# A change to a kernel

A Trainium2 kernel in raw Bass. Each change is traced through the code before it is run; then its result is given, and at the end why.

## The inputs

The reference program's inputs, by name, type and shape:

~~~text
L0_attn_x: float32 [2, 512, 256]
L0_attn_qkv_w: float32 [3072, 256]
L0_attn_qkv_b: float32 [3072]
L0_attn_out_w: float32 [256, 2048]
L0_attn_out_b: float32 [256]
L0_attn_sinks: float32 [32]
L0_ffn_ln1_w: float32 [256]
L0_ffn_wq: float32 [256, 2048]
L0_ffn_wk: float32 [256, 512]
L0_ffn_wv: float32 [256, 512]
L0_ffn_wo: float32 [2048, 256]
L0_ffn_ln2_w: float32 [256]
L0_ffn_gate_w: float32 [256, 8]
L0_ffn_w1: float32 [8, 256, 1024]
L0_ffn_w2: float32 [8, 1024, 256]
L0_ffn_w3: float32 [8, 256, 1024]
L0_c: float32 [2, 256]
L0_wmod: float32 [256, 1536]
~~~

## The kernel

This version passes the check below. Parts that the changes do not touch are left out, as marked.

~~~python
from contextlib import ExitStack
import concourse.bass as bass
from concourse import mybir
F32 = mybir.dt.float32
F32R = mybir.dt.float32r
U32 = mybir.dt.uint32
I32 = mybir.dt.int32
ALU = mybir.AluOpType
ACT = mybir.ActivationFunctionType
P = 128
BATCH, SEQ, D = 2, 512, 256
NT = BATCH * SEQ // P
TB = SEQ // P
KC = D // P
HD = 64
HALF = HD // 2
NKV, QM = 8, 4
HQ = QM * HD
QKV = HQ + 2 * HD
# ... lines 20 to 55 left out
    for first, part in ((0, 2), (3, 3), (9, 4), (12, 5)):
# ... lines 57 to 74 left out
ITEM, HIGH, PAIR, OUT = {}, {}, {}, []
def count_items():
# ... lines 77 to 80 left out
    high = 0
    for p, item in enumerate(every):
        ITEM[item] = p + 1
        high += by_scalar(item)
        HIGH[item] = high
# ... lines 86 to 91 left out
def turns(u):
    return 0 <= u < NU and ahead(u) is not None and ahead(u)[2] == 1 and ahead(u)[:2] in TURN
def build(nc, x, w_attn, wo_attn, b_attn, outb, sinks, w_ffn, wo_ffn, ln1, ln2, gate, w_moe,
          cT, wmod, rope_cos, rope_sin, mask_win, mask_causal, ident, expert_ids, before, xg, yg, out):
    qd = nc.dram_tensor("qd", (2, P, 4, SEQ), F32, kind="Internal").ap()
    kd = nc.dram_tensor("kd", (2, P, 4, SEQ), F32, kind="Internal").ap()
    ctx = ExitStack()
    with ctx:
        def sb(name, shape, dt=F32):
            return ctx.enter_context(nc.sbuf_tensor(name, shape, dt))
        of_attention = ExitStack()
        def sb_att(name, shape, dt=F32):
# ... lines 104 to 110 stand in the diff
        ln1_b = sb("ln1_b", [P, D])
        ln2_b = sb("ln2_b", [P, D])
        ids = sb("ids", [P, NE])
        modb = sb("modb", [P, BATCH, NMOD])
        xN = sb("xN", [P, NT, D])
# ... lines 116 to 120 left out
        ones = sb("ones", [P, P])
        cS = sb("cS", [P, KC * BATCH])
        cE = sb("cE", [P, KC * BATCH])
# ... lines 124 to 126 left out
        stats = sb("stats", [P, NT, 6])
        mv = sb("mv", [P, NT, 2])
        vare = sb("vare", [P, NT])
        ssq = sb("ssq", [P, NT])
        sd = sb("sd", [P, NT])
        rs = sb("rs", [P, NT])
        graw = sb("graw", [P, KC, NE])
        gw = sb("gw", [P, KC, 2 * NE], F32R)
        pick = sb_att("pick", [P, P], F32R)
        biasv = sb_att("biasv", [P, NKV * HD], F32R)
        bq = sb_att("bq", [P, 2, NKV])
        bk = sb_att("bk", [P, 2, 2])
        mcau = sb_att("mcau", [P, SEQ])
# ... lines 140 to 147 left out
        wqraw = sb_att("wqraw", [P, KC, HQ])
        wkvraw = sb_att("wkvraw", [P, KC, 4 * HD])
        woraw = sb_att("woraw", [P, 2 * D])
        wqh = sb_att("wqh", [P, 2, KC, HQ], F32R)
        wql = sb_att("wql", [P, 2, KC, HQ], F32R)
        wkvh = sb_att("wkvh", [P, 2, KC, 4 * HD], F32R)
        wkvl = sb_att("wkvl", [P, 2, KC, 4 * HD], F32R)
# ... lines 155 to 159 left out
        tmp = sb_att("tmp", [P, 4, SEQ])
        vpad = sb_att("vpad", [P, 2, 2, TB, 9 * HD], F32R)
# ... lines 162 to 164 left out
        rdenx = sb_att("rdenx", [P, QM * HD])
# ... lines 166 to 169 left out
        biasraw = oS[0:33, :, :].rearrange("p c n -> p (c n)")
# ... lines 171 to 173 left out
        costok = tmp[:, 0, 0:TB * HD].rearrange("p (t d) -> p t d", t=TB)
        sintok = tmp[:, 1, 0:TB * HD].rearrange("p (t d) -> p t d", t=TB)
# ... lines 176 to 203 left out
        slots = sb("slots", [P, 2 * NT], U32)
        slots_out = sb("slots_out", [P, 2 * NT], U32)
        order = sb("order", [P, 2, NT])
        share = sb("share", [P, 2, NT])
        above = sb("above", [P, NE, NT])
        slotf = sb("slotf", [P, NT, NE])
        junk = sb("junk", [P, 1])
        base_i = sb("base_i", [P, NE + 1], I32)
        last_i = sb("last_i", [P, 1], I32)
        wgt_hi = [sb(f"wgt_hi{i}", [P, EW], F32R) for i in range(2)]
        wgt_lo = [sb(f"wgt_lo{i}", [P, EW], F32R) for i in range(2)]
        fh, fl = (wgt_lo[1][:, i * NT * D:(i + 1) * NT * D].rearrange("p (t d) -> p t d", t=NT) for i in range(2))
        sel = wgt_hi[1][:, 0:NT * TP].rearrange("p (t n) -> p t n", t=NT)
# ... lines 217 to 247 left out
        turned = [psX[0], psX[1], psS[1], psO]
        first_banks = [psP, psO, psX[0], psX[1]]
# ... lines 250 to 258 stand in the diff
        ld_wq = sem("ld_wq")
        ld_wkv = sem("ld_wkv")
# ... lines 261 to 274 left out
        st_xg = sem("st_xg")
        st_y = sem("st_y")
# ... lines 277 to 282 stand in the diff
        v_stat = sem("v_stat")
        v_aggr = sem("v_aggr")
# ... lines 285 to 287 left out
        v_pj = sem("v_pj")
# ... lines 289 to 301 left out
        a_ec = sem("a_ec")
        a_root = sem("a_root")
        a_rt = sem("a_rt")
        a_bias = sem("a_bias")
# ... lines 306 to 324 left out
        r_sum = sem("r_sum")
# ... lines 326 to 387 left out
        def _(sp):
            def load_wq(g):
                wait(sp, g_wq, g)
                w = (w_attn if g < NG // 2 else w_ffn)[g % NKV].rearrange("p (k c) -> p k c", k=KC)
                for k in range(KC):
                    for r in range(2):
                        dst = wqraw[:, k, r * P:(r + 1) * P]
                        if g < NG // 2:
                            src = w[:, k, 0:HQ].rearrange("p (h r d) -> p h r d", h=QM, r=2)[:, :, r, :]
                            dst = dst.rearrange("p (h d) -> p h d", h=QM)
                        else:
                            src = w[:, k, r * P:(r + 1) * P]
                        sp.dma_start(dst, src).then_inc(ld_wq, 16)
            def load_wkv(quad, which):
                wait(sp, g_wkv, 2 * quad + which)
                four = (w_attn if quad < NQUAD // 2 else w_ffn)[4 * (quad % 2):4 * (quad % 2) + 4]
                for k in range(KC):
                    at = k * QKV + HQ + which * HD
                    for r in range(2):
                        src = four[:, :, at + r * HALF:at + (r + 1) * HALF].rearrange("g p d -> p g d")
                        if which == 0 and quad < NQUAD // 2:
                            dst = wkvraw[:, k, r * P:(r + 1) * P].rearrange("p (g d) -> p g d", g=4)
                        else:
                            dst = wkvraw[:, k, :].rearrange("p (g r d) -> p g r d", g=4, r=2)[:, :, r, :]
                        sp.dma_start(dst, src).then_inc(ld_wkv, 16)
            def load_wo(g):
                wait(sp, g_wo, g)
                sp.dma_start(woraw[:, :], (wo_attn if g < NG // 2 else wo_ffn)[g % NKV]).then_inc(ld_wo, 16)
            def store_q(g):
                if g < NG // 2:
                    sp.wait_ge(g_pl, 2 * TURN["q", g])
                else:
                    sp.wait_ge(v_pj, ITEM["q", g, 1])
                wait(sp, ld_q, 64 * (g - 1))
                sp.dma_start(qd[g % 2], st[:, :, :, :].bitcast(F32).rearrange("p c r n -> p (c r) n")).then_inc(st_out, 16)
            def place_q(g):
# ... lines 424 to 433 left out
                else:
                    for c in range(2):
                        for r in range(2):
                            dst = qE[64 * c:64 * c + 64, slot, :, :].rearrange("p (i r) n -> p i r n", r=2)[:, :, r, :]
                            sp.dma_start(dst.bitcast(F32), qd[slot, 64 * r:64 * r + 64, 2 * c:2 * c + 2, :]).then_inc(ld_q, 16)
            def store_k(quad):
# ... lines 440 to 446 left out
                else:
                    sp.wait_ge(v_pj, ITEM["k", quad, 1])
                wait(sp, ld_kt, 64 * min(4 * (quad - 1), NG // 2) + 32 * max(4 * (quad - 1) - NG // 2, 0))
                sp.dma_start(kd[slot], st[:, :, :, :].bitcast(F32).rearrange("p c r n -> p (c r) n")).then_inc(st_out, 16)
            def place_k(g):
# ... lines 452 to 458 left out
                src = kd[quad % 2].rearrange("p (c r) n -> p c r n", c=2)
                if g < NG // 2:
                    for b in range(4):
                        sp.dma_start(kT[32 * b:32 * b + 32, g % 2, :, :].bitcast(F32),
                                     src[32 * i:32 * i + 32, :, b % 2, :]).then_inc(ld_kt, 16)
                else:
                    m, r = divmod(i, 2)
                    for b in range(2):
                        sp.dma_start(kT[64 * b:64 * b + 64, g % 2, :, :].bitcast(F32),
                                     src[64 * r:64 * r + 64, :, m, :]).then_inc(ld_kt, 16)
            def load_expert(e, pieces):
                gone = first_pass_of(sp, e - 1) if e > 1 else None
                for q in pieces:
                    if e == 1:
                        sp.wait_ge(w_pl, q + 1) if q < NPC - 2 else sp.wait_ge(w_lo, 3 * (q - 5))
# ... lines 474 to 509 stand in the diff
                place_q(g)
            def step_window(u):
# ... lines 512 to 520 left out
                if m == 2:
                    load_wq(g + 4)
# ... lines 523 to 528 left out
                if m == 6:
                    load_wq(g + 5)
# ... lines 531 to 535 left out
                if m == 10:
                    store_k(quad + 1)
                    load_wq(g + 6)
# ... lines 539 to 611 left out
            for t in range(NT):
                sp.wait_ge(v_out, t + 1)
                sp.dma_start(out[t // TB, t % TB * P:(t % TB + 1) * P, :], xN[:, t, :]).then_inc(st_res, 16)
            sp.wait_ge(st_res, 16 * NT)
        @block.gpsimd
        def _(pool):
            G = nc.gpsimd
            GA, GB = modb[:, :, 2 * D:3 * D], modb[:, :, 5 * D:6 * D]
            gsign = cB[:, :, :].rearrange("p n q -> p (n q)").rearrange("p (b d) -> p b d", b=BATCH)
            done = [0]
            def link(ins):
                done[0] += 1
                ins.then_inc(g_seq, 1)
                pool.wait_ge(g_seq, done[0])
# ... lines 626 to 636 left out
            def low_wq(g):
                pool.wait_ge(a_wqh, g + 1)
                apart(pool)
                G.tensor_tensor(wql[:, g % 2, :, :], wqraw[:, :, :], wqh[:, g % 2, :, :], ALU.subtract).then_inc(g_wq, 1)
            def low_wkv(quad, which):
                pool.wait_ge(a_wkvh, 2 * quad + which + 1)
                apart(pool)
                G.tensor_tensor(wkvl[:, which, :, :], wkvraw[:, :, :], wkvh[:, which, :, :], ALU.subtract).then_inc(g_wkv, 1)
            def low_wo(g):
                pool.wait_ge(a_woh, g + 1)
                apart(pool)
                G.tensor_tensor(wol[:, g % 2, :], woraw[:, :], woh[:, g % 2, :], ALU.subtract).then_inc(g_wo, 1)
# ... lines 649 to 660 left out
            def rope_sum(pair):
                pool.wait_ge(v_pj, ITEM[pair + (1,)])
                apart(pool)
                G.tensor_tensor(tmp[:, 0, :], tmp[:, 0, :], tmp[:, 1, :], ALU.subtract).then_inc(r_sum, 1)
                G.tensor_tensor(tmp[:, 2, :], tmp[:, 2, :], tmp[:, 3, :], ALU.add).then_inc(r_sum, 1)
            def rope_low(pair):
                n = TURN[pair]
                for r in range(2):
                    pool.wait_ge(a_rh, 2 * n - 1 + r)
                    apart(pool)
                    G.tensor_tensor(st[:, 1, r, :], tmp[:, 2 * r, :], st[:, 0, r, :], ALU.subtract).then_inc(g_pl, 1)
            def out_low(u):
                pool.wait_ge(a_oh, u + 1)
                apart(pool)
                G.tensor_tensor(ol[:, u % 2, :], oS[:, u % 2, :], oh[:, u % 2, :], ALU.subtract).then_inc(g_ol, 1)
            def spread(u):
# ... lines 677 to 679 left out
                G.tensor_copy(rdenx[:, :].rearrange("p (h d) -> p h d", h=QM),
                              rden[:, u % 4, :].unsqueeze(2).broadcast_to([P, QM, HD])).then_inc(g_rx, 1)
            def residual(t):
# ... lines 683 to 685 left out
                G.tensor_tensor(xN[:, t, :], xN[:, t, :], yN[:, t, :], ALU.add).then_inc(g_x, 1)
            def tables(piece):
                if piece == 0:
                    pool.wait_ge(v_pj, ITEM["q", NG // 2 - 1, 1])
                    link(G.memset(iota[:, 0:1], 0.0))
                elif piece < 10:
                    n = 1 << (piece - 1)
                    m = min(2 * n, TP)
                    link(G.tensor_scalar(iota[:, n:m], iota[:, 0:m - n], float(n), None, ALU.add))
# ... lines 695 to 701 left out
            def step(u):
# ... lines 703 to 709 left out
                if turns(u - 1):
                    rope_low(ahead(u - 1)[:2])
                if u < NU:
                    low_weights(u)
                if turns(u):
                    rope_sum(ahead(u)[:2])
# ... lines 716 to 724 left out
            G.memset(sq[:, :], 0.0).then_inc(g_zero, 1)
            pads = vpad[:, :, :, :, 0:8 * HD].rearrange("p a c t (g x) -> p (a c t) g x", x=2 * HD)[:, :, :, 0:HD]
            G.memset(pads.bitcast(F32), 0.0)
# ... lines 728 to 741 stand in the diff
            pool.wait_ge(v_h, 4 * TB + NT)
            for t in range(NT):
                pool.wait_ge(a_fh, t + 1)
                apart(pool)
                G.tensor_tensor(fl[:, t, :], rows_of(t), fh[:, t, :], ALU.subtract).then_inc(g_fl, 1)
            for q in range(NPC - 2):
                pool.wait_ge(w_hi, q + 1)
                apart(pool)
                at = slice(q * PC, (q + 1) * PC)
                G.tensor_tensor(wgt_lo[0][:, at], raw_piece(q), wgt_hi[0][:, at], ALU.subtract).then_inc(w_pl, 1)
# ... lines 752 to 761 left out
            def low_piece(e, i, q):
                pool.wait_ge(w_hi, NPC * i + NPC + q + 1)
                apart(pool)
                at = slice(q * PC, (q + 1) * PC)
                G.tensor_tensor(wgt_lo[(e + 1) % 2][:, at], raw_piece(q), wgt_hi[(e + 1) % 2][:, at], ALU.subtract)\
# ... lines 767 to 805 left out
        def _(pe):
            mm = nc.tensor.matmul
            turn = nc.tensor.transpose
# ... lines 809 to 815 stand in the diff
                              start=(k == 0), stop=(k == KC - 1))
                last.then_inc(s_mod, 1)
            def turn_trig():
                pe.wait_ge(ld_i, 16)
                for i in range(2):
                    pe.wait_ge(a_trig, i + 1)
                    for t in range(TB):
                        last = turn(psY[i][:, t * P:(t + 1) * P], tmp[:, 2 + i, t * P:(t + 1) * P], idn[:, :])
                    last.then_inc(s_trig, 1)
            def begin_item(item):
                wait(pe, v_pj, ITEM[item] - (4 if ITEM[item] <= N_FIRST else 1))
                return bank_of(item)
            def project_q(g, i):
                ps = begin_item(("q", g, i))
                seg = g // NKV
                pe.wait_ge(g_wq, g + 1)
                pe.wait_ge(v_pj, ITEM["f", 2 * seg + 1, 0])
# ... lines 833 to 839 left out
            def project_k(quad, i):
# ... lines 841 to 843 left out
                pe.wait_ge(v_pj, ITEM["f", 2 * seg + 1, 0])
# ... lines 845 to 851 left out
            def project_v(quad, t):
# ... lines 853 to 855 left out
                pe.wait_ge(v_pj, ITEM["f", 2 * seg + 1, 0])
# ... lines 857 to 859 left out
                if bias and quad == 0 and t == 0:
                    pe.wait_ge(a_bias, 1)
# ... lines 862 to 879 left out
            def project(item):
                kind, index, part = item
# ... lines 882 to 916 left out
            def values(u, k):
                kt = KT[u] + k + 1
                if k == 0:
                    wait(pe, v_os, u)
                    if u % QUAD < TB:
                        pe.wait_ge(v_pj, ITEM["v", u // QUAD, u % TB])
# ... lines 923 to 1005 left out
            modulation(0)
            modulation(1)
            turn_trig()
            for n in range(2):
                turn_features(n)
            for i in range(2):
# ... lines 1012 to 1025 stand in the diff
                    step_window(u)
                else:
                    step_causal(u)
# ... lines 1029 to 1037 left out
            pe.wait_ge(v_pj, ITEM["f", 9, 0])
# ... lines 1039 to 1055 left out
            mm(psP[:, 0:NT * NE], ones[:, :], picks, start=True, stop=True).then_inc(s_rank, 1)
# ... lines 1057 to 1139 left out
            turn_output(first_pass_of(pe, NE))
        @block.scalar
        def _(act):
# ... lines 1143 to 1149 stand in the diff
                act.wait_ge(s_pj, ITEM[item])
                ps = bank_of(item)
                if kind == "f":
                    at = index % TB * 2 * P
                    copy(hTh[:, :, at:at + 2 * P], ps[:, :].rearrange("p (k n) -> p k n", k=KC)).then_inc(a_pj, 1)
                elif kind == "v":
                    if index >= 2:
                        act.wait_ge(s_PV, KT[QUAD * (index - 1)])
                    if index == 0 and part == 0:
                        act.wait_ge(g_pad, 1)
                    dst = vpad[:, index % 2, 0, part, HD:9 * HD].rearrange("p (g x) -> p g x", x=2 * HD)[:, :, 0:HD]
                    copy(dst, ps[:, 0:4 * HD].rearrange("p (g d) -> p g d", g=4)).then_inc(a_pj, 1)
                else:
                    if part == 0:
                        act.wait_ge(st_out, OUT[PAIR[kind, index] - 1])
                    copy(st[:, 0, part, :], ps[:, :]).then_inc(a_pj, 1)
            def exp_head(u, j):
# ... lines 1167 to 1170 left out
                nc.scalar.activation(pj, pj, ACT.Exp, bias=nmax[:, u % 4, j:j + 1], scale=-1.0,
                                     accum_out=sums[:, u % 4, j:j + 1]).then_inc(a_exp, 1)
            def sink_exp(u):
                act.wait_ge(v_es, u + 1)
                wait(act, v_den, u - 3)
                nc.scalar.activation(esink[:, u % 4, :], esin[:, u % 4, :], ACT.Exp).then_inc(a_es, 1)
            def probs_hi(u, k):
# ... lines 1178 to 1180 left out
                copy(pTh[:, kt % 2, :], psX[kt % 2][:, :]).then_inc(a_ph, 1)
            def scale_of(u):
                act.wait_ge(s_rx, u + 1)
                wait(act, v_os, u - 1)
                copy(rS[:, u % 2, :], psO[:, 2 * P:4 * P]).then_inc(a_rx, 1)
            def out_hi(u):
                act.wait_ge(v_os, u + 1)
                wait(act, s_Y, u - 1)
                copy(oh[:, u % 2, :], oS[:, u % 2, :]).then_inc(a_oh, 1)
# ... lines 1190 to 1205 left out
            def between(u):
                seg, r = divmod(u, SEGU)
                b = (seg - 1) % BATCH
                if seg == 0 and r % 2 == 1:
                    if r // 2 < 15:
# ... lines 1211 to 1230 stand in the diff
            def high_wq(g):
                act.wait_ge(ld_wq, 64 * (g + 1))
                if g >= 2:
                    act.wait_ge(s_pj, ITEM["q", g - 2, 1])
                copy(wqh[:, g % 2, :, :], wqraw[:, :, :]).then_inc(a_wqh, 1)
            def high_wkv(quad, which):
                act.wait_ge(ld_wkv, 64 * (2 * quad + which + 1))
                if quad:
                    act.wait_ge(s_pj, ITEM["v", quad - 1, TB - 1] if which else ITEM["k", quad - 1, 1])
                copy(wkvh[:, which, :, :], wkvraw[:, :, :]).then_inc(a_wkvh, 1)
            def high_wo(g):
                act.wait_ge(ld_wo, 16 * (g + 1))
                if g >= 2:
                    act.wait_ge(s_Y, TB * (g - 1))
                copy(woh[:, g % 2, :], woraw[:, :]).then_inc(a_woh, 1)
            def high_weights(u):
                quad, m = divmod(u, QUAD)
                for at, part in ((0, 3), (4, 4), (8, 5), (12, 6)):
                    if m == at and 4 * quad + part < NG:
                        high_wq(4 * quad + part)
                for at, part in ((1, 0), (5, 1), (9, 2), (13, 3)):
                    if m == at and 4 * quad + part > 0:
                        high_wo(4 * quad + part)
                if m == 2 and quad + 1 < NQUAD:
                    high_wkv(quad + 1, 1)
                if m == 10 and quad + 2 < NQUAD:
                    high_wkv(quad + 2, 0)
            def rope_high(pair):
                n = TURN[pair]
                if PAIR[pair] > 0:
                    act.wait_ge(st_out, OUT[PAIR[pair] - 1])
                for r in range(2):
                    act.wait_ge(r_sum, 2 * n - 1 + r)
                    copy(st[:, 0, r, :], tmp[:, 2 * r, :]).then_inc(a_rh, 1)
# ... lines 1265 to 1287 left out
            def step_causal(u):
# ... lines 1289 to 1308 left out
                if now and ahead(u):
                    high(ahead(u))
# ... lines 1311 to 1317 left out
            b_q = b_attn.rearrange("(g c) -> c g", c=QKV)
            def load_bias(j):
                for r in range(2):
                    at = j * HD + r * HALF
                    act.dma_start(bq[32 * j:32 * j + 32, r, :], b_q[at:at + HALF, :], allow_slow_non_contiguous=True).then_inc(ld_k, 16)
# ... lines 1323 to 1361 stand in the diff
                else:
                    if u == NU:
                        nc.scalar.activation(junk[:, :], ones[:, 0:1], ACT.Sqrt)
                    step_causal(u)
# ... lines 1366 to 1372 stand in the diff
                act.wait_ge(s_ht, t - TB + 1)
                copy(hTh[:, :, t * P:(t + 1) * P], turned[t - TB][:, 0:D].rearrange("p (k n) -> p k n", k=KC)).then_inc(a_hth, 1)
            for t in range(TB, NT):
                features_hi(t)
            def split_hi(e, q):
                act.wait_ge(ld_e[q], 16 * (e + 1))
                copy(wgt_hi[e % 2][:, q * PC:(q + 1) * PC], raw_piece(q)).then_inc(w_hi, 1)
            def tokens_hi(i):
                act.wait_ge(s_x, i + 1)
                for k in range(KC):
                    copy(xTh[:, k, :], psTr[k][:, 0:TP]).then_inc(a_x, 1)
            def output(i):
                act.wait_ge(m_dn, i + 1)
                copy(ysbT[:, 0, :], psD[0][:, 0:TP]).then_inc(a_yd, 1)
            def store(i, first=None, j=None):
                act.wait_ge(s_yt, i + 1)
                if first is None:
# ... lines 1390 to 1393 left out
                copy(ysb[:, 0:2, :], psTr[0][:, :].rearrange("p (j d) -> p j d", d=D)).then_inc(a_yo, 1)
# ... lines 1395 to 1398 left out
            def one(e, i, j, ahead):
                output(i)
                for f in range(NF):
# ... lines 1402 to 1406 left out
                    copy(gTh[:, f % NR, :], gated[:, f % 2, :]).then_inc(m_gh, 1)
# ... lines 1408 to 1419 left out
            nc.scalar.activation(pr[:, :, :], logit[:, :, :], ACT.Exp).then_inc(a_rt, 1)
# ... lines 1421 to 1428 left out
        def _(dve):
            V = nc.vector
            reached = {}
            def link(ins, signal=v_seq):
                reached[signal.name] = reached.get(signal.name, 0) + 1
                ins.then_inc(signal, 1)
                dve.wait_ge(signal, reached[signal.name])
            def modulation_rows(n):
                c, b = n // BATCH, n % BATCH
                dve.wait_ge(s_mod, n + 1)
                V.tensor_copy(modb[:, b, c * 512:(c + 1) * 512], psS[n % 2][:, :]).then_inc(v_mod, 1)
            SA, CA, GA, SB, CB, GB = (modb[:, :, i * D:(i + 1) * D] for i in range(6))
# ... lines 1441 to 1444 left out
            def finish_root(n, at):
                dve.wait_ge(a_root, n + 1)
                link(V.reciprocal(rs[:, at], sd[:, at]))
# ... lines 1448 to 1450 left out
            def aggregate(tiles, at):
                done = reached.get(v_aggr.name, 0)
                for t in tiles:
                    V.bn_aggr(mv[:, t, :], stats[:, t, :]).then_inc(v_aggr, 1)
                reached[v_aggr.name] = done + len(tiles)
                dve.wait_ge(v_aggr, done + len(tiles))
                link(V.tensor_scalar(vare[:, at], mv[:, at, 1], EPS, None, ALU.add), v_var)
            def rope(pair, part):
                kind, index = pair
                dve.wait_ge(s_pj, ITEM[kind, index, part])
                ps = bank_of((kind, index, part))
                if pair == ("k", 0):
                    dst = tmp0
                else:
                    dst = tmp
                    if part == 0:
                        wait(dve, g_pl, 2 * (TURN[pair] - 1))
                bias = bq[:, part, index % NKV:index % NKV + 1] if kind == "q" else bk[:, part, index % 2:index % 2 + 1]
                apart(dve)
                V.scalar_tensor_tensor(dst[:, 2 * part, :] if part == 0 else dst[:, 2, :], ps[:, :], bias, cosT[:, :],
                                       ALU.add, ALU.mult)
                ins = V.scalar_tensor_tensor(dst[:, 3, :] if part == 0 else dst[:, 1, :], ps[:, :], bias, sinT[:, :],
                                             ALU.add, ALU.mult)
                ins.then_inc(v_pj, 1)
            def low(item):
                kind, index, part = item
                dve.wait_ge(a_pj, HIGH[item])
                ps = bank_of(item)
                if kind == "f":
                    at = index % TB * 2 * P
                    V.tensor_tensor(hTl[:, :, at:at + 2 * P], ps[:, :].rearrange("p (k n) -> p k n", k=KC),
                                    hTh[:, :, at:at + 2 * P], ALU.subtract).then_inc(v_pj, 1)
                elif kind == "v":
                    lo, hi = (vpad[:, index % 2, c, part, HD:9 * HD].rearrange("p (g x) -> p g x", x=2 * HD)[:, :, 0:HD]
                              for c in (1, 0))
                    V.tensor_tensor(lo, ps[:, 0:4 * HD].rearrange("p (g d) -> p g d", g=4), hi, ALU.subtract).then_inc(v_pj, 1)
                else:
                    V.tensor_tensor(st[:, 1, part, :], ps[:, :], st[:, 0, part, :], ALU.subtract).then_inc(v_pj, 1)
# ... lines 1489 to 1493 left out
            def mask_max(u, j):
# ... lines 1495 to 1500 left out
                V.tensor_tensor_reduce(probs(u, j), psS[j % 2][:, 0:n], mcau[:, SEQ - n:], -SCALE, 3e38,
                                       ALU.add, ALU.min, nmax[:, u % 4, j:j + 1]).then_inc(v_max, 1)
            def sink_in(u):
# ... lines 1504 to 1506 left out
                V.tensor_tensor(esin[:, u % 4, :], sink_b[:, g * QM:(g + 1) * QM], nmax[:, u % 4, :], ALU.add).then_inc(v_es, 1)
            def denominator(u):
                dve.wait_ge(a_exp, QM * (u + 1))
                d = sums
                if windowed(u):
                    dve.wait_ge(a_es, u + 1)
                    V.tensor_tensor(den[:, u % 4, :], sums[:, u % 4, :], esink[:, u % 4, :], ALU.add).then_inc(v_den, 1)
# ... lines 1514 to 1516 left out
            def probs_lo(u, k):
                kt = KT[u] + k + 1
                dve.wait_ge(a_ph, kt)
                V.tensor_tensor(pTl[:, kt % 2, :], psX[kt % 2][:, :], pTh[:, kt % 2, :], ALU.subtract).then_inc(v_pl, 1)
# ... lines 1521 to 1525 left out
            def take_y(n):
# ... lines 1527 to 1529 left out
                src = psY[t // 2][:, t % 2 * D:(t % 2 + 1) * D]
                V.tensor_tensor(yN[:, tile, :], src, outb_b[:, :] if seg < 2 else yN[:, tile, :], ALU.add).then_inc(v_ye, 1)
            def between(u):
                seg, r = divmod(u, SEGU)
                b = (seg - 1) % BATCH
                at = slice(b * TB, (b + 1) * TB)
# ... lines 1536 to 1538 left out
                if seg == 0 and r in (12, 13):
                    for i in range(2):
                        t = TB + 2 * (r - 12) + i
                        modulate(hb[:, t % TB, :], xN, t, CA, SA).then_inc(v_h, 1)
                if seg in (1, 2):
                    if 4 <= r <= 7:
                        t = b * TB + r - 4
                        dve.wait_ge(g_x, t + 1)
                        V.bn_stats(stats[:, t, :], xN[:, t, :]).then_inc(v_stat, 1)
                    if r == 7:
                        dve.wait_ge(v_stat, NT + TB * seg)
# ... lines 1550 to 1556 stand in the diff
                    if r == 12:
# ... lines 1558 to 1564 stand in the diff
                                                   ALU.mult, ALU.mult).then_inc(v_h, 1)
                if seg == 3:
                    if r == 8:
# ... lines 1568 to 1574 stand in the diff
                V.scalar_tensor_tensor(rows_of(t), yN[:, t, :], rs[:, t:t + 1], ln2_b[:, :],
                                       ALU.mult, ALU.mult).then_inc(v_h, 1)
            def step_window(u):
# ... lines 1578 to 1595 left out
            def step_causal(u):
# ... lines 1597 to 1616 left out
                    probs_lo(u - 2, 1)
                if now:
                    mask_max(u, 3)
# ... lines 1620 to 1657 stand in the diff
            V.tensor_tensor(tmp0[:, 0, :], tmp0[:, 0, :], tmp0[:, 1, :], ALU.subtract).then_inc(v_k0, 1)
            V.tensor_tensor(tmp0[:, 2, :], tmp0[:, 2, :], tmp0[:, 3, :], ALU.add).then_inc(v_k0, 1)
            for r in range(2):
                dve.wait_ge(a_k0, r + 1)
                last = V.tensor_tensor(st0[:, 1, r, :], tmp0[:, 2 * r, :], st0[:, 0, r, :], ALU.subtract)
# ... lines 1663 to 1676 stand in the diff
            link(V.tensor_tensor(gw[:, :, NE:2 * NE], graw[:, :, :], gw[:, :, 0:NE], ALU.subtract), v_gate)
            for u in range(NU + 5):
                if u == 2 * SEGU:
                    dve.wait_ge(v_max, QM * u)
                    link(V.memset(mcau[:, 2 * P:3 * P], 0.0))
# ... lines 1682 to 1685 left out
            at = slice(TB, NT)
            mean_square(4 * TB, at)
            parts = psS[0][:, 0:NT * 2 * NE].rearrange("p (t c e) -> p t e c", c=2, e=NE)
            def best(tiles):
                dve.wait_ge(s_rt, tiles[-1] + 1)
                of = slice(tiles[0], tiles[-1] + 1)
                link(V.tensor_reduce(logit[:, of, :], parts[:, of], mybir.AxisListType.X, ALU.add))
                for t in tiles:
                    last = V.max(top[:, t, :], logit[:, t, :])
                link(last)
                for t in tiles:
# ... lines 1697 to 1703 stand in the diff
                dve.wait_ge(a_hth, t - TB + 1)
                V.tensor_tensor(hTl[:, :, t * P:(t + 1) * P], turned[t - TB][:, 0:D].rearrange("p (k n) -> p k n", k=KC),
                                hTh[:, :, t * P:(t + 1) * P], ALU.subtract).then_inc(v_htl, 1)
# ... lines 1707 to 1713 left out
            link(V.tensor_reduce(picked[:, :, :], cc[:, :, :, :].rearrange("p i t e -> p t e i"), mybir.AxisListType.X, ALU.add), v_pick)
# ... lines 1715 to 1719 left out
            link(V.tensor_reduce(runs[:, :, :], sums9, mybir.AxisListType.X, ALU.add))
            link(V.tensor_tensor(slotf[:, :, :], psO[:, 0:NT * NE].rearrange("p (t e) -> p t e", e=NE), runs[:, 0:NT, :], ALU.add))
            link(V.tensor_tensor(above[:, :, :], runs[:, NT, :].unsqueeze(2).broadcast_to([P, NE, NT]),
                                 boundp.unsqueeze(1).broadcast_to([P, NE, NT]), ALU.is_gt))
            link(V.tensor_reduce(ntil, above[:, :, :], mybir.AxisListType.X, ALU.add))
            sums1 = parts9[:, 0:(NE + 1) * NE].rearrange("p (e s) -> p e s", s=NE)
            link(V.tensor_tensor(sums1, ntil.unsqueeze(1).broadcast_to([P, NE + 1, NE]), earlier, ALU.mult))
            link(V.tensor_reduce(bases, sums1, mybir.AxisListType.X, ALU.add))
            link(V.tensor_copy(base_i[:, :], bases))
            link(V.scalar_tensor_tensor(based, bases[:, 0:NE].unsqueeze(1).broadcast_to([P, NT, NE]), float(TP),
                                        slotf[:, :, :], ALU.mult, ALU.add))
            link(V.tensor_tensor(chosen[:, :, :, :], based.unsqueeze(1).broadcast_to([P, 2, NT, NE]), cc[:, :, :, :], ALU.mult))
            link(V.tensor_reduce(slotr[:, :], chosen[:, :, :, :].rearrange("p i t e -> p (i t) e"), mybir.AxisListType.X, ALU.add))
# ... lines 1733 to 1739 left out
            link(V.tensor_scalar(slots_out[:, :], order[:, :, :].rearrange("p i t -> p (i t)"), float(TP), None, ALU.add),
# ... lines 1741 to 1759 left out
            def split_lo(e, q, done):
                at = slice(q * PC, (q + 1) * PC)
                dve.wait_ge(w_hi, done + q + 1)
                V.tensor_tensor(wgt_lo[e % 2][:, at], raw_piece(q), wgt_hi[e % 2][:, at], ALU.subtract).then_inc(w_lo, 1 if e else 3)
# ... lines 1764 to 1783 left out
            def one(e, i, j, ahead):
                output(i)
                for f in range(NF):
# ... lines 1787 to 1790 left out
                    V.tensor_tensor(gTl[:, f % NR, :], gated[:, f % 2, :], gTh[:, f % NR, :], ALU.subtract).then_inc(m_gl, 1)
# ... lines 1792 to 1809 left out
            for t in range(NT):
# ... lines 1811 to 1814 left out
                V.tensor_tensor(xN[:, t, :], xN[:, t, :], yN[:, t, :], ALU.add).then_inc(v_out, 1)
def _tables():
# ... lines 1817 to 1822 left out
    low = half * math.log(icl / (beta * 2 * math.pi)) / math.log(theta)
    high = half * math.log(icl / (alpha * 2 * math.pi)) / math.log(theta)
# ... lines 1825 to 1835 left out
    before = np.where(j <= i, NEG, 0.0)
    mask_win = np.concatenate([before, causal], 1).astype(np.float32)
    mask_causal = np.concatenate([np.zeros((P, SEQ - P)), causal], 1).astype(np.float32)
# ... lines 1839 to 1890 left out
~~~

## The check

Each version is built for the chip and then run in the instruction-level simulator with its race detector on. The run must end, and the outputs must be finite and agree with the reference within bounds. A version can fail by a data race, a semaphore race, a deadlock, NaN or inf, wrong values, a read of memory that it has not written, or a refusal by the build. The simulator fills memory that was never written with NaN and refuses most reads of bytes that still belong to an earlier tile.

## Change 1, to the kernel above

~~~diff
--- before.py
+++ after.py
@@ -104,7 +104,7 @@
             return of_attention.enter_context(nc.sbuf_tensor(name, shape, dt))
         def sem(name):
             return ctx.enter_context(nc.semaphore(name))
-        N_CONST = 9
+        N_CONST = 5
         idn = sb("idn", [P, P])
         sink_b = sb("sink_b", [P, NKV * QM])
         outb_b = sb("outb_b", [P, D])
@@ -250,9 +250,11 @@
         def bank_of(item):
             n = ITEM[item] - 1
             return first_banks[n % 4] if n < N_FIRST else psP
+        ld_s = sem("ld_s")
         ld_c = sem("ld_c")
+        ld_p = sem("ld_p")
         ld_m = sem("ld_m")
-        ld_x = sem("ld_x")
+        ld_x = [sem("ld_x0"), sem("ld_x1")]
         ld_k = sem("ld_k")
         ld_t = sem("ld_t")
         ld_i = sem("ld_i")
@@ -277,6 +279,7 @@
         st_z = sem("st_z")
         st_res = sem("st_res")
         v_seq = sem("v_seq")
+        v_pad = sem("v_pad")
         v_cb = sem("v_cb")
         v_mod = sem("v_mod")
         v_gate = sem("v_gate")
@@ -474,36 +477,34 @@
                     elif e > 1:
                         sp.wait_ge(w_lo, 6 * gone + q + 1) if q < NPC - 2 else sp.wait_ge(w_pl, 2 * gone + q - 1)
                     sp.dma_start(raw_piece(q), w_moe[e, :, q * PC:(q + 1) * PC]).then_inc(ld_e[q], 16)
-            sp.dma_start(cS[:, :], cT).then_inc(ld_c, 16)
+            sp.dma_start(cS[:, :], cT).then_inc(ld_s, 16)
             wm = wmod.rearrange("p k (c n) -> p k c n", c=3)
             ws = wmod_s.rearrange("p k (c n) -> p k c n", c=3)
             sp.dma_start(ws[:, :, 0, :], wm[:, :, 0, :]).then_inc(ld_c, 16)
-            sp.dma_start(xN[:, :, :], x.rearrange("b (t p) d -> p (b t) d", p=P)).then_inc(ld_x, 16)
+            def load_x(b):
+                sp.dma_start(xN[:, b * TB:(b + 1) * TB, :], x[b].rearrange("(t p) d -> p t d", p=P)).then_inc(ld_x[b], 16)
+            load_x(0)
+            load_wq(0)
             for dst, src in ((costok, rope_cos), (sintok, rope_sin)):
                 sp.dma_start(dst[:, :, :], src).then_inc(ld_t, 16)
             sp.dma_start(idn[:, :], ident).then_inc(ld_i, 16)
-            load_wq(0)
             load_wkv(0, 0)
-            sp.dma_start(graw[:, :, :], gate).then_inc(ld_k, 16)
-            for dst, src in ((mcau[:, 0:2 * P], mask_causal[:, 0:2 * P]), (mcau[:, 2 * P:4 * P], mask_win)):
-                sp.dma_start(dst, src).then_inc(ld_k, 16)
-            sp.dma_start(ws[:, :, 1:3, :], wm[:, :, 1:3, :]).then_inc(ld_m, 16)
+            load_x(1)
             for dst, src in ((sink_b, sinks), (outb_b, outb), (ln1_b, ln1), (ln2_b, ln2), (ids, expert_ids)):
                 sp.dma_start(dst[:, :], src.partition_broadcast(P)).then_inc(ld_k, 16)
-            b_v = b_attn.rearrange("(g c) -> g c", c=QKV)[:, HQ + HD:QKV].partition_broadcast(33)
-            sp.dma_start(biasraw.rearrange("p (g d) -> p g d", g=NKV), b_v).then_inc(ld_k, 16)
             load_wkv(0, 1)
+            load_wq(1)
+            sp.dma_start(ws[:, :, 1:3, :], wm[:, :, 1:3, :]).then_inc(ld_m, 16)
             load_wo(0)
-            load_wq(1)
+            load_wq(2)
             store_q(0)
             store_k(0)
             place_q(0)
             place_k(0)
-            load_wq(2)
             load_wkv(1, 0)
+            load_wq(3)
             store_q(1)
             place_q(1)
-            load_wq(3)
             load_wkv(1, 1)
             def place(g):
                 place_k(g)
@@ -728,14 +729,18 @@
             G.memset(vpad[:, :, :, :, 8 * HD:9 * HD].rearrange("p a c t x -> p (a c t) x").bitcast(F32), 0.0).then_inc(g_pad, 1)
             low_wq(0)
             low_wkv(0, 0)
-            rope_low(("q", 0))
+            pool.dma_start(graw[:, :, :], gate).then_inc(ld_p, 16)
+            b_v = b_attn.rearrange("(g c) -> g c", c=QKV)[:, HQ + HD:QKV].partition_broadcast(33)
+            pool.dma_start(biasraw.rearrange("p (g d) -> p g d", g=NKV), b_v).then_inc(ld_p, 16)
+            for dst, src in ((mcau[:, 0:2 * P], mask_causal[:, 0:2 * P]), (mcau[:, 2 * P:4 * P], mask_win)):
+                pool.dma_start(dst, src).then_inc(ld_p, 16)
             low_wkv(0, 1)
             low_wq(1)
+            rope_low(("q", 0))
+            low_wq(2)
             low_wo(0)
-            rope_sum(("q", 1))
+            low_wkv(1, 0)
             rope_low(("q", 1))
-            low_wkv(1, 0)
-            low_wq(2)
             for u in range(NU + 5):
                 step(u)
             pool.wait_ge(s_Y, NU)
@@ -809,7 +814,7 @@
             def modulation(n):
                 c, b = n // BATCH, n % BATCH
                 if b == 0:
-                    pe.wait_ge(ld_c, 32) if c == 0 else pe.wait_ge(ld_m, 16)
+                    pe.wait_ge(ld_c, 16) if c == 0 else pe.wait_ge(ld_m, 16)
                 wait(pe, v_mod, n - 1)
                 for k in range(KC):
                     last = mm(psS[n % 2][:, :], cB[:, k * BATCH + b, :], wmod_s[:, k, c * 512:(c + 1) * 512],
@@ -1012,14 +1017,12 @@
                 project_q(0, i)
             for i in range(2):
                 project_k(0, i)
-            for n in (2, 3):
-                modulation(n)
             for t in range(TB):
                 project_v(0, t)
-            for n in (4, 5):
-                modulation(n)
             for i in range(2):
                 project_q(1, i)
+            for n in range(2, 6):
+                modulation(n)
             pe.wait_ge(v_mod, 3 * BATCH)
             for u in range(NU + 5):
                 if u < 2 * SEGU:
@@ -1143,7 +1146,7 @@
             copy = lambda o, i: nc.scalar.activation(o, i, ACT.Copy)
             def root(n, b):
                 act.wait_ge(v_var, n + 1)
-                at = slice(0, NT) if b is None else slice(b * TB, (b + 1) * TB)
+                at = slice(b * TB, (b + 1) * TB)
                 nc.scalar.activation(sd[:, at], vare[:, at], ACT.Sqrt).then_inc(a_root, 1)
             def high(item):
                 kind, index, part = item
@@ -1211,20 +1214,20 @@
                         clear(r // 2)
                 if seg in (1, 2):
                     if r == 8:
-                        root(2 * seg - 1, b)
+                        root(2 * seg, b)
                     if r in (10, 11):
                         for i in range(2):
                             n = TB * (seg - 1) + 2 * (r - 10) + i
                             square(n, (v_u, n + 1))
                     if r == 12:
-                        root(2 * seg, b)
+                        root(2 * seg + 1, b)
                 if seg == 3:
                     if r in (5, 6):
                         for i in range(2):
                             t = 2 * (r - 5) + i
                             square(t, (v_ye, 2 * TB + t + 1))
                     if r == 9:
-                        root(5, b)
+                        root(6, b)
                 if seg == 4 and r in (2, 4):
                     for i in range(2):
                         square(TB + r - 2 + i, (v_ye, 3 * TB + r - 1 + i))
@@ -1323,39 +1326,41 @@
                     at = HQ + r * HALF
                     act.dma_start(bk[32 * j:32 * j + 32, r, :], b_q[at:at + HALF, j::4], allow_slow_non_contiguous=True).then_inc(ld_k, 16)
             load_bias(0)
+            act.wait_ge(ld_s, 16)
+            nc.scalar.activation(cE[:, :], cS[:, :], ACT.Exp, scale=-1.0).then_inc(a_ec, 1)
+            nc.scalar.activation(sd[:, 0:1], cE[:, 0:1], ACT.Sqrt)
             load_bias(1)
-            act.wait_ge(ld_c, 32)
-            nc.scalar.activation(cE[:, :], cS[:, :], ACT.Exp, scale=-1.0).then_inc(a_ec, 1)
-            load_bias(2)
-            load_bias(3)
             high_wq(0)
+            root(0, 0)
             act.wait_ge(ld_t, 32)
             for i, src in ((0, costok), (1, sintok)):
                 copy(tmp[:, 2 + i, :].rearrange("p (t j d) -> p t j d", t=TB, j=4),
                      src[:, :, HALF:HD].unsqueeze(2).broadcast_to([P, TB, 4, HALF])).then_inc(a_trig, 1)
-            root(0, None)
+            load_bias(2)
+            load_bias(3)
             high_wkv(0, 0)
+            high(("f", 0, 0))
             for i, dst in ((0, cosT), (1, sinT)):
                 act.wait_ge(s_trig, i + 1)
                 copy(dst[:, :], psY[i][:, :]).then_inc(a_trig, 1)
-            for n in range(2):
-                high(("f", n, 0))
+            high(("f", 1, 0))
             act.wait_ge(g_zero, 1)
+            high_wkv(0, 1)
+            root(1, 1)
+            act.wait_ge(ld_p, 16 * 4)
+            act.wait_ge(v_pad, 1)
+            copy(biasv[0:33, :], biasraw).then_inc(a_bias, 1)
+            high_wq(1)
             rope_high(("q", 0))
             for r in range(2):
                 act.wait_ge(v_k0, 1 + r)
                 copy(st0[:, 0, r, :], tmp0[:, 2 * r, :]).then_inc(a_k0, 1)
-            act.wait_ge(ld_k, 16 * (N_CONST + 16))
-            act.wait_ge(v_seq, 1)
-            copy(biasv[0:33, :], biasraw).then_inc(a_bias, 1)
-            high_wkv(0, 1)
-            high_wq(1)
-            high_wo(0)
             for t in range(TB):
                 high(("v", 0, t))
+            high_wq(2)
+            high_wo(0)
+            high_wkv(1, 0)
             rope_high(("q", 1))
-            high_wkv(1, 0)
-            high_wq(2)
             for u in range(NU + 5):
                 if u < 2 * SEGU:
                     step_window(u)
@@ -1366,7 +1371,7 @@
             def features_hi(t):
                 act.wait_ge(v_h, 4 * TB + t + 1)
                 copy(fh[:, t, :], rows_of(t)).then_inc(a_fh, 1)
-            root(6, 1)
+            root(7, 1)
             for t in range(TB):
                 features_hi(t)
             for t in range(TB, NT):
@@ -1550,7 +1555,7 @@
                         aggregate(range(b * TB, (b + 1) * TB), at)
                     if r in (9, 10):
                         if r == 9:
-                            finish_root(2 * seg - 1, at)
+                            finish_root(2 * seg, at)
                         for i in range(2):
                             t = b * TB + 2 * (r - 9) + i
                             modulate(yN[:, t, :], xN, t, CB, SB).then_inc(v_u, 1)
@@ -1558,7 +1563,7 @@
                         mean_square(TB * seg, at)
                     if r in (13, 14):
                         if r == 13:
-                            finish_root(2 * seg, at)
+                            finish_root(2 * seg + 1, at)
                         for i in range(2):
                             t = b * TB + 2 * (r - 13) + i
                             V.scalar_tensor_tensor(hb[:, t % TB, :], yN[:, t, :], rs[:, t:t + 1], ln1_b[:, :],
@@ -1568,7 +1573,7 @@
                         mean_square(3 * TB, at)
                     if r in (12, 13):
                         if r == 12:
-                            finish_root(5, at)
+                            finish_root(6, at)
                         for i in range(2):
                             expert_features(2 * (r - 12) + i)
             def expert_features(t):
@@ -1620,38 +1625,46 @@
                 if nk > 2:
                     probs_lo(u - 2, 2)
                 between(u)
-            link(V.memset(biasv[:, :].bitcast(F32), 0.0))
-            link(V.memset(pick[:, :].bitcast(F32), 0.0))
             link(V.memset(ones[:, :], 1.0))
-            for row in (0, 32):
-                link(V.tensor_copy(pick[row:row + 1, :], ones[row:row + 1, :]))
             dve.wait_ge(a_ec, 1)
             link(V.tensor_scalar(cD[:, :], cE[:, :], 1.0, None, ALU.add))
             link(V.reciprocal(cR[:, :], cD[:, :]))
             link(V.tensor_tensor(cD[:, :], cS[:, :], cR[:, :], ALU.mult))
             for n in range(KC * BATCH):
                 link(V.tensor_scalar(cB[:, n, :], ones[:, :], cD[:, n:n + 1], None, ALU.mult), v_cb)
-            dve.wait_ge(ld_x, 16)
-            for t in range(NT):
-                V.bn_stats(stats[:, t, :], xN[:, t, :]).then_inc(v_stat, 1)
-            dve.wait_ge(v_stat, NT)
-            aggregate(range(NT), slice(0, NT))
-            modulation_rows(0)
-            modulation_rows(1)
-            dve.wait_ge(v_mod, 2)
-            link(V.tensor_scalar(CA, CA, 1.0, None, ALU.add))
-            finish_root(0, slice(0, NT))
+            def statistics(b):
+                dve.wait_ge(ld_x[b], 16)
+                for t in range(b * TB, (b + 1) * TB):
+                    V.bn_stats(stats[:, t, :], xN[:, t, :]).then_inc(v_stat, 1)
+                dve.wait_ge(v_stat, (b + 1) * TB)
+                aggregate(range(b * TB, (b + 1) * TB), slice(b * TB, (b + 1) * TB))
+            def first_rows(b):
+                modulation_rows(b)
+                dve.wait_ge(v_mod, b + 1)
+                link(V.tensor_scalar(CA[:, b, :], CA[:, b, :], 1.0, None, ALU.add))
+            statistics(0)
+            first_rows(0)
+            finish_root(0, slice(0, TB))
             for t in range(TB):
                 modulate(hb[:, t, :], xN, t, CA, SA).then_inc(v_h, 1)
-            for n in range(2):
-                low(("f", n, 0))
+            low(("f", 0, 0))
+            low(("f", 1, 0))
+            first_rows(1)
+            statistics(1)
+            link(V.memset(biasv[:, :].bitcast(F32), 0.0), v_pad)
+            link(V.memset(pick[:, :].bitcast(F32), 0.0))
+            for row in (0, 32):
+                link(V.tensor_copy(pick[row:row + 1, :], ones[row:row + 1, :]))
+            finish_root(1, slice(TB, NT))
             dve.wait_ge(ld_k, 16 * (N_CONST + 16))
             dve.wait_ge(a_trig, 4)
-            rope(("q", 0), 0)
-            rope(("q", 0), 1)
-            dve.wait_ge(v_pj, ITEM["q", 0, 1])
-            V.tensor_tensor(tmp[:, 0, :], tmp[:, 0, :], tmp[:, 1, :], ALU.subtract).then_inc(r_sum, 1)
-            V.tensor_tensor(tmp[:, 2, :], tmp[:, 2, :], tmp[:, 3, :], ALU.add).then_inc(r_sum, 1)
+            def rope_both(pair):
+                for part in range(2):
+                    rope(pair, part)
+                dve.wait_ge(v_pj, ITEM[pair + (1,)])
+                for r, op in ((0, ALU.subtract), (1, ALU.add)):
+                    V.tensor_tensor(tmp[:, 2 * r, :], tmp[:, 2 * r, :], tmp[:, 2 * r + 1, :], op).then_inc(r_sum, 1)
+            rope_both(("q", 0))
             rope(("k", 0), 0)
             rope(("k", 0), 1)
             dve.wait_ge(v_pj, ITEM["k", 0, 1])
@@ -1663,14 +1676,12 @@
             last.then_inc(v_k0, 1)
             dve.wait_ge(a_bias, 1)
             V.tensor_tensor(biasv[32:33, :], biasraw[32:33, :], biasv[32:33, :], ALU.subtract).then_inc(v_k0, 1)
-            for n in (2, 3):
-                modulation_rows(n)
             for t in range(TB):
                 low(("v", 0, t))
-            for n in (4, 5):
+            rope_both(("q", 1))
+            for n in range(2, 6):
                 modulation_rows(n)
-            rope(("q", 1), 0)
-            rope(("q", 1), 1)
+            dve.wait_ge(ld_p, 16 * 4)
             dve.wait_ge(v_mod, 6)
             link(V.tensor_scalar(CB, CB, 1.0, None, ALU.add))
             link(V.tensor_copy(gw[:, :, 0:NE], graw[:, :, :]))
@@ -1697,7 +1708,7 @@
                     last = V.max_index(topi[:, t, :], top[:, t, :], logit[:, t, :])
                 link(last)
             best(range(TB))
-            finish_root(6, at)
+            finish_root(7, at)
             for t in range(TB, NT):
                 expert_features(t)
             for t in range(TB, NT):
~~~

### Trace

1. The diff, hunk by hunk.
- N_CONST goes from 9 to 5.
- New semaphores ld_s, ld_p and v_pad; ld_x becomes a pair.
- SP: cS signals ld_s, x is split by batch, the weight loads are reordered, and graw, biasraw and mcau leave SP.
- Pool: four DMAs on ld_p, `rope_low(("q", 0))` moves later, `rope_sum(("q", 1))` goes, and low_wq(2), low_wo(0) and low_wkv(1, 0) are reordered.
- PE: ld_c 32 becomes 16, and modulation(2..5) moves behind project_q(1).
- ACT: root takes a batch; its indices rise by one; the start is reordered; a Sqrt of cE[:, 0:1] into sd[:, 0:1] is added.
- DVE: biasv and pick are cleared later, statistics are per batch, the q 1 sums move here, and the finish_root indices rise.

2. DMA counts. ld_k: five constants on SP, plus load_bias(0..3) with four DMAs each, gives 21; DVE waits 16 * (5 + 16) = 336. ld_p: graw, biasraw and two mcau parts give 64; ACT and DVE both wait 64. Each wait is for the full total, so an intermediate count cannot satisfy it. ld_c now has one DMA and PE waits 16. ld_x[b] has one DMA each. cS: ACT waits ld_s 16, and DVE reads cS behind `dve.wait_ge(a_ec, 1)`. These close.

3. Moved readers. biasraw is read on ACT behind ld_p 64, then on DVE behind a_bias. The biasv clear carries v_pad, which ACT awaits before it copies rows 0:33. mcau and graw are read on DVE after `dve.wait_ge(ld_p, 16 * 4)`, which precedes the gw copy and every mask_max. No early read remains among the printed lines.

4. Does PE read pick before its later write? The first project_v goes through begin_item. With items f 0, f 1, q 0 (two), k 0 (two), then v, v(0, 0) is item 7, so PE waits v_pj 3, the first q rope. DVE issues that rope after the linked pick copies. The wait covers pick.

5. Root numbering. Before: 0 at the start, 1 and 2 in seg 1, 3 and 4 in seg 2, 5 in seg 3, 6 last. Now statistics(0) and (1) take 0 and 1; seg 1 uses 2 and 3, seg 2 uses 4 and 5, seg 3 uses 6, and the tail 7. ACT's root and DVE's finish_root agree at each. v_stat reaches 4, then 8, so `NT + TB * seg` still holds. A consistent shift.

6. Is there a cycle at the start? ACT: cE, high_wq(0), root(0, 0), trig, high_wkv(0, 0), f 0. root(0, 0) needs statistics(0), which needs load_x(0), second in SP's data loads. PE needs a_trig 2 for turn_trig, and ACT gives it before waiting for f 0. DVE low f 0 and f 1 need ACT's two highs, both ahead of root(1, 1). DVE then runs statistics(1) and v_pad, which ACT awaits. SP load_wkv(0, 1) needs g_wkv 1, and pool gives it before its DMAs. load_wq(1) needs g_wq 1; load_wq(2) needs g_wq 2, from low_wq(1) after ACT's high_wq(1). No loop so far.

7. Further along: load_wkv(1, 0) waits g_wkv 2 and stands before load_wq(3), which waits g_wq 3 from low_wq(2). Pool issues low_wq(2) before low_wkv(1, 0). store_q(1) waits g_pl 4 from rope_low(q 1), after low_wkv(1, 0), whose load is already issued. store_q(0) waits g_pl 2, and pool reaches that without SP's later loads. The printed waits make progress; place_q's and store_k's first lines are left out.

8. r_sum: DVE now makes increments 1 to 4. rope_high(q 1) waits 3 and 4. The next increments are pool's, behind the v_pj of a later pair, which DVE raises later in its order. Inside rope_both, `dve.wait_ge(v_pj, ITEM[pair + (1,)])` separates the products from the sums, and rope(q 1, 0) waits g_pl 2 before overwriting tmp. Not a semaphore race.

9. PSUM: modulation(2) reuses psS[0] after v_mod 1, and modulation(5) uses psS[1] after v_mod 4. PE still waits v_mod 6 before the steps. Where wmod_s lives is left out, so its longer life cannot be judged.

10. The new ACT pair: `nc.scalar.activation(cE[:, :], cS[:, :], ACT.Exp, scale=-1.0).then_inc(a_ec, 1)` is followed at once by `nc.scalar.activation(sd[:, 0:1], cE[:, 0:1], ACT.Sqrt)`. Does anything make the second wait for the first's write? a_ec is incremented, but only DVE awaits it; no act.wait_ge stands between. The Trainium skill, on the Vector engine, reports stale same-engine reads with no semaphore, and names the same for a ScalarE accumulator output used as the next op's scale; the semaphore removes it. ScalarE's strict FIFO states issue order, and the skill reports ≈93 ns of overlap between back-to-back ACTIVATEs. cE[:, 0:1] is therefore read with nothing ordering it after its write.

11. Does the kernel treat such pairs as needing a wait? DVE's and pool's link wait on their own semaphore after each producer, and rope_both waits v_pj on its own engine. The earlier table warm-up reads ones, written by DVE, into junk. The new one reads bytes that its neighbour has just written. Its result is dead: root(0, 0) overwrites sd[:, 0:4] before a_root, so values cannot go wrong; only the ordering is at issue.

12. Weighing: counts, numbering, rope sums and queues hold on the printed lines. The one access without an ordering wait is the Sqrt's read of cE. It is met early and on every schedule, provided the detector counts ScalarE read-after-write as unordered, which the page supports but does not settle for a plain input. The forecast is a data race there, with a pass as the main alternative.

Verdict before the run: it fails with a data race (chance of passing: 45 in 100).

### Result

The version failed with a data race.

~~~text
RaceCondition: Single-core race (core 0)
READ(cE) without proper synchronization with prior op WRITE(cE) which is Activation instruction #5, but this READ is only synchronized with Activation instructions through #0.
Prior Instruction I-13035 : ACT Activation wait:S[ld_s]>=16 out=[dt.float32@cE_set:[[4, 128], [1, 4]]] in=[dt.float32@cS_set:[[4, 128], [1, 4]], 0, -1, 0] func=ActivationFunctionType.Exp  update:S[a_ec]++1
Current Instruction I-13036 : ACT Activation out=[dt.float32@sd_set:[[8, 128], [1, 1]]] in=[dt.float32@cE_set:[[4, 128], [1, 1]], 0, 1, 0] func=ActivationFunctionType.Sqrt 
~~~

## Trying a fix

Step 10 found it: I-13035, Activation #5, writes `cE`; I-13036 reads it, ordered only through #0. The Sqrt needs a wait for `a_ec` 1. Its `sd[:, 0:1]` write likewise meets `root(0, 0)` unordered, so column TB serves: `root(1, 1)` follows the `s_trig` waits.

~~~diff
--- before.py
+++ after.py
@@ -1329,5 +1329,6 @@
             act.wait_ge(ld_s, 16)
             nc.scalar.activation(cE[:, :], cS[:, :], ACT.Exp, scale=-1.0).then_inc(a_ec, 1)
-            nc.scalar.activation(sd[:, 0:1], cE[:, 0:1], ACT.Sqrt)
+            act.wait_ge(a_ec, 1)
+            nc.scalar.activation(sd[:, TB:TB + 1], cE[:, 0:1], ACT.Sqrt)
             load_bias(1)
             high_wq(0)
~~~

The new wait orders the read after the Exp that raises `a_ec`, whose only increment it is, so no count changes and no loop forms. The next write of column TB follows `s_trig`, which PE raises after ACT's later `a_trig` increments, so it is ordered too. The remaining risk is a fault the first one hid, such as the longer life of `wmod_s` or the left-out lines; a pass is more likely. Chance of passing: 77 in 100.

The patched version passed the check.

The run confirms that the wait closes the reported race and that no further fault shows in the simulator; the patched version was not run on a chip. It cures the fault and keeps the warm-up. Moving the result to column TB was not tested alone, so the run does not prove that it was needed.

## Why change 1 failed

The rule, from the message: a ScalarE read of bytes that an earlier ScalarE instruction wrote needs a wait or an explicit drain, even on the same engine. Before the change the printed reader of cE was DVE, behind `dve.wait_ge(a_ec, 1)`; the Sqrt added a reader on ACT, which that wait does not order.

The Trainium skill, on the Vector engine, reports stale same-engine reads without a semaphore, one ScalarE case among them: an accumulator output used as the next op's scale. A plain ScalarE input is not that case. A stale value would land in bytes that root(0, 0) writes again behind it on the same ScalarE queue before raising a_root. By the code, a stale read there would change no output; the change was not run on a chip.

The trace in hindsight. The forecast was right, and step 10 decided it. Step 6 has one false count: "load_x(0), second in SP's data loads"; cS and the first part of ws come before it, so it is third. The progress argument is unchanged. Step 12's "The one access without an ordering wait" is too narrow: root(0, 0) writes sd[:, 0:1] again after the Sqrt, and no wait of ACT between them covers the Sqrt, so those two writes have only queue order. The message does not name that pair, and the patched version removes it by writing column TB. Step 12's doubt whether the detector counts a plain ScalarE read-after-write is settled by the message. Step 4 rests on left-out lines for the item order, N_FIRST and the matmul that reads pick; step 7 concedes the unseen starts of place_q and store_k, and step 9 the place of wmod_s. The pass settles in the simulator, for lines the patch leaves alone, that the moved loads, root numbering and start order meet the check.

To carry over. When a ScalarE instruction such as a table warm-up is added, check whether an earlier ScalarE instruction wrote its input; if so, ScalarE itself must first have waited on the writer's semaphore, or on one raised only after that write is done, or an explicit drain on ScalarE must stand between the two, even when the result is thrown away.
